# A change to a kernel

A Trainium2 kernel in raw Bass. Each change is traced through the code before it is run; then its result is given, and at the end why.

## The inputs

From the reference program:

~~~python
kernel_name = 'mk_flamingo_gated_d1_seqx_r8_75d11d'
~~~

The reference program's inputs, by name, type and shape:

~~~text
x: float32 [4, 512, 128]
ctx_1024: float32 [4, 77, 128]
mask_BxS2_bk0: bool [4, 77]
g_xattn: float32 [1]
g_ffn: float32 [1]
L0_xattn_W_Q: float32 [128, 128]
L0_xattn_b_Q: float32 [128]
L0_xattn_W_K: float32 [128, 128]
L0_xattn_b_K: float32 [128]
L0_xattn_W_V: float32 [128, 128]
L0_xattn_b_V: float32 [128]
L0_xattn_W_O: float32 [128, 128]
L0_xattn_b_O: float32 [128]
L0_ffn_Wr: float32 [128, 8]
L0_ffn_Wg: float32 [8, 128, 64]
L0_ffn_Wu: float32 [8, 128, 64]
L0_ffn_Wd: float32 [8, 64, 128]
L0_ffn_Sg: float32 [128, 128]
L0_ffn_Su: float32 [128, 128]
L0_ffn_Sd: float32 [128, 128]
L0_ffn_expert_bias: float32 [8]
~~~

## The kernel

This version passes the check below. Parts that the changes do not touch are left out, as marked.

~~~python
from contextlib import ExitStack
import concourse.bass as bass
from concourse import mybir
F32 = mybir.dt.float32
F32R = mybir.dt.float32r
U8 = mybir.dt.uint8
ALU = mybir.AluOpType
ACT = mybir.ActivationFunctionType
AX = mybir.AxisListType
P = 128
B = 4
S = 512
D = 128
NT = S // P
H = 16
DH = D // H
LK = 77
G = 4
HG = H // G
GR = HG * DH
# ... lines 21 to 24 left out
HALF = 2 * GK
NC = 5
CH = 2 * NC
GS = 436
E = 8
# ... lines 30 to 39 left out
MAXIMA = G * NT
# ... lines 41 to 43 left out
def kx_parts(half, c):
    parts = []
    if P * c < GK:
        parts.append((2 * half, 2 * half * GS + P * c))
    if P * c + chunk_rows(c) > GK:
# ... lines 49 to 66 stand in the diff
    return [b for b, at in enumerate(STEP[stage]) if at == step]
def max_due(step):
    pairs = []
    for b, (before, start, run) in enumerate(MAX_RUNS):
        if start <= step < start + len(run):
            done = before + sum(run[:step - start])
            pairs += [(b, n) for n in range(done, done + run[step - start])]
    return pairs[:(len(pairs) + 1) // 2], pairs[(len(pairs) + 1) // 2:]
# ... lines 75 to 90 stand in the diff
def ffn_chunk(n):
    b, k = n // FC, n % FC
    return b, (k - 1) % FC if b < B - 1 else k
def build(nc, x, ctx, mask, mask_t, g_att, g_ffn, w_q, b_q, b_qx, w_k, b_k, w_v, b_v, w_o, b_o,
          w_r, w_g, w_u, w_d, s_g, s_u, s_d, e_bias, out):
    with ExitStack() as stack:
        def sb(name, shape, dt=F32):
            return stack.enter_context(nc.sbuf_tensor(name, shape, dt))
        def ps(name):
            return stack.enter_context(nc.psum_tensor(name, [P, 512], F32))
        def sem(name):
            return stack.enter_context(nc.semaphore(name))
        X = sb("X", [P, B, NT, D])
        XR = sb("XR", [P, B, NT, D])
# ... lines 105 to 113 left out
        ID = sb("ID", [P, P])
        NEG_HALF = sb("NEG_HALF", [P, NT]); EULER = sb("EULER", [P, NT])
# ... lines 116 to 128 left out
        WRX = sb("WRX", [D, 2, E], F32R)
        WDG = sb("WDG", [P, FC, D])
        INV = sb("INV", [LK, B, LK]); RV = sb("RV", [LK, B])
        NV = sb("NV", [LK, B]); NV1 = sb("NV1", [LK, B]); RNV = sb("RNV", [LK, B])
        VC = sb("VC", [LK, B]); ALLM = sb("ALLM", [LK, B]); VE = sb("VE", [LK, B])
        AI = sb("AI", [LK, B, 2, LK])
# ... lines 135 to 140 stand in the diff
        KF = sb("KF", [KR, 2, G, LK]); KS = sb("KS", [KR, 2, G, LK], F32R)
        KX = sb("KX", [KR + MR, QB, G * GS], F32R)
        VF = sb("VF", [LK, 2, 2, D // 2])
        VRH = sb("VRH", [LK, 2, 4, D // 2], F32R); VRL = sb("VRL", [LK, 2, 2, D // 2], F32R)
        VBD = sb("VBD", [P, QB, NC, 2, P])
        MX = sb("MX", [P, B, NT, H])
        MHL = sb("MHL", [P, B, NT, G, 2, HG], F32R)
        MT = sb("MT", [2 * H, 2, S], F32R)
        PROB = sb("PROB", [P, PR, S])
        LD = sb("LD", [P, S]); RD = sb("RD", [P, S])
# ... lines 151 to 156 stand in the diff
        LG = sb("LG", [P, B, NT, E]); LG2 = sb("LG2", [P, B, NT, E])
        EQ = sb("EQ", [P, B, 2, NT, E]); CA = sb("CA", [P, B, 2, NT, E]); OH = sb("OH", [P, B, 2, NT, E])
        M12 = sb("M12", [P, B, 2, NT]); RK = sb("RK", [P, B, 2, NT])
        DM = sb("DM", [P, B, NT]); EX = sb("EX", [P, B, NT]); SM = sb("SM", [P, B, NT])
        W1 = sb("W1", [P, B, NT]); W2 = sb("W2", [P, B, NT])
        RA = sb("RA", [P, B, NT, E]); RB = sb("RB", [P, B, NT, E]); RW = sb("RW", [P, B, NT, E])
        RHL = sb("RHL", [P, B, NT, 2, E], F32R)
        RWT = sb("RWT", [2 * E, B, S], F32R)
        MT0, IND = RWT[:, B - 2:B], X2L[0:H].rearrange("p b s -> p (b s)")[:, S:S + HALF]
# ... lines 166 to 170 left out
        pre = ps("pre")
        post = ps("post")
        rw_bank, y_bank = acc[0], [pre, acc[1]]
        d_x = [sem(f"d_x{b}") for b in range(B)]
        d_mask = sem("d_mask"); d_ctx = sem("d_ctx"); d_att = sem("d_att"); d_ffn = sem("d_ffn")
        d_wq = sem("d_wq"); d_wk = sem("d_wk"); d_wv = sem("d_wv"); d_gate = sem("d_gate"); d_bq = sem("d_bq"); d_bq1 = sem("d_bq1")
        d_bk = sem("d_bk")
        d_q = [sem(f"d_q{b}") for b in range(B)]
        d_m = [sem(f"d_m{b}") for b in range(B)]
        d_out = [sem(f"d_out{b}") for b in range(B)]
        pool_step = sem("pool_step")
        const_ready = sem("const_ready")
        xb_ready = sem("xb_ready"); rs1_ready = sem("rs1_ready"); rs2_ready = sem("rs2_ready")
        ex_ready = sem("ex_ready"); wffn_ready = sem("wffn_ready")
        dve = sem("dve")
        prep = sem("prep")
        var1_ready = sem("var1_ready"); xn_ready = sem("xn_ready"); ql_ready = sem("ql_ready")
        ct_ready = sem("ct_ready"); ks_ready = sem("ks_ready"); vr_ready = sem("vr_ready")
        vbd_ready = sem("vbd_ready"); mhl_ready = sem("mhl_ready");
# ... lines 190 to 196 stand in the diff
        ct_done = sem("ct_done"); q0_done = sem("q0_done")
        tanh_ready = sem("tanh_ready"); ind_ready = sem("ind_ready")
        xnt_ready = sem("xnt_ready"); qh_ready = sem("qh_ready"); kx_ready = sem("kx_ready")
        exp_ready = sem("exp_ready"); ln_ready = sem("ln_ready"); rd_ready = sem("rd_ready")
        x2h_ready = sem("x2h_ready"); silu_ready = sem("silu_ready")
        filled = sem("filled")
        t1_done = sem("t1_done"); q_done = sem("q_done"); bo_done = sem("bo_done")
        s_done = sem("s_done"); pv_done = sem("pv_done");
        o_done = sem("o_done"); t2_done = sem("t2_done"); lg_done = sem("lg_done");
        gate_done = sem("gate_done"); rw_done = sem("rw_done"); y_chunk = sem("y_chunk"); y_done = sem("y_done")
# ... lines 207 to 212 stand in the diff
            return ap.rearrange("b (p t) d -> b p t d", t=NT)[b]
        def col(ap):
# ... lines 215 to 218 left out
        def _(sp):
            sp.dma_start(X[:, 0], tok(x, 0)).then_inc(d_x[0], 16)
            sp.dma_start(MASK8[:], mask.rearrange("(o b) k -> o b k", o=1).to_broadcast([LK, B, LK])).then_inc(d_mask, 16)
            sp.dma_start(MASKT[:], mask_t).then_inc(d_mask, 16)
            sp.dma_start(CTX[:], ctx.rearrange("b k d -> k b d")).then_inc(d_ctx, 16)
            sp.dma_start(X[:, 1], tok(x, 1)).then_inc(d_x[1], 16)
            sp.dma_start(WV[:], w_v).then_inc(d_wv, 16)
            sp.dma_start(BQ[:], col(b_q)).then_inc(d_bq1, 16)
            sp.dma_start(X[:, 2], tok(x, 2)).then_inc(d_x[2], 16)
            sp.dma_start(X[:, 3], tok(x, 3)).then_inc(d_x[3], 16)
            def send_q(b):
                if b >= QB:
                    sp.wait_ge(s_done, CH * (b - QB + 1))
                sp.wait_ge(qh_ready, b)
                for term, src in enumerate((QH, QH, QL)):
                    if src is QL:
                        sp.wait_ge(ql_ready, b)
                    for g in range(G):
                        rows = slice(GR * g, GR * g + GR)
                        sp.dma_start(QX[GR * term:GR * term + GR, b % QB, g, :].bitcast(F32),
                                     src[rows, b % 2, :].bitcast(F32)).then_inc(d_q[b], 16)
# ... lines 240 to 246 stand in the diff
            sp.dma_start(WGU[:, 0, 0:EC * P].rearrange("d (e f) -> d e f", e=E), w_g.rearrange("e d f -> d e f")).then_inc(d_ffn, 16)
            sp.dma_start(WGU[:, 1, 0:EC * P].rearrange("d (e f) -> d e f", e=E), w_u.rearrange("e d f -> d e f")).then_inc(d_ffn, 16)
            sp.dma_start(WGU[:, 0, EC * P:], s_g).then_inc(d_ffn, 16)
            sp.dma_start(WGU[:, 1, EC * P:], s_u).then_inc(d_ffn, 16)
            sp.dma_start(WD[:, 0:EC, :], w_d.rearrange("(c e) f d -> (e f) c d", c=EC)).then_inc(d_ffn, 16)
            sp.dma_start(WD[:, EC, :], s_d).then_inc(d_ffn, 16)
            sp.dma_start(WR[:], w_r).then_inc(d_ffn, 16)
            send_q(1)
# ... lines 255 to 261 stand in the diff
                sp.wait_ge(out_ready, b + 1)
                sp.dma_start(tok(out, b), OUT[:, b % 2]).then_inc(d_out[b], 16)
            for half in range(2):
                tiles = slice(NT // 2 * half, NT // 2 * (half + 1))
                sp.wait_ge(out_ready, B + half)
                sp.dma_start(tok(out, B - 1)[:, tiles], OUT[:, (B - 1) % 2, tiles]).then_inc(d_out[B - 1], 16)
            for b in range(B):
                sp.wait_ge(d_out[b], 32 if b == B - 1 else 16)
        @block.gpsimd
        def _(pool):
            steps = [0]
            def step(ins):
                steps[0] += 1
                ins.then_inc(pool_step, 1)
                pool.wait_ge(pool_step, steps[0])
            step(pool.memset(ID[:], 0.0))
            pool.affine_select(out=ID[:], in_=ID[:], compare_op=ALU.not_equal, fill=1.0, base=0,
                               pattern=[[-1, P]], channel_multiplier=1).then_inc(const_ready, 1)
            step(pool.memset(NEG_HALF[:], -0.5))
# ... lines 281 to 295 stand in the diff
            pool.affine_select(out=BD[:], in_=BD[:], compare_op=ALU.is_ge, fill=0.0, base=LK - 1,
                               pattern=[[-P, NC], [LK, H // 2], [0, DH]], channel_multiplier=-1).then_inc(const_ready, 2)
# ... lines 298 to 308 left out
            def residual_bias(b):
                pool.wait_ge(d_x[b], 16)
                pool.wait_ge(bias_ready, 1)
                pool.tensor_tensor(XR[:, b], X[:, b], BIAS[:].unsqueeze(1).to_broadcast([P, NT, D]), ALU.add).then_inc(xb_ready, 1)
# ... lines 313 to 316 left out
            pool.tensor_tensor(WRX[:, 1], WR[:], WRX[:, 0].bitcast(F32), ALU.subtract).then_inc(wffn_ready, 1)
            pool.tensor_tensor(WGUL[:], WGU[:], WGUH[:].bitcast(F32), ALU.subtract).then_inc(wffn_ready, 1)
# ... lines 319 to 327 stand in the diff
                    if b + 1 < B:
# ... lines 329 to 335 stand in the diff
        @block.scalar
        def _(act):
# ... lines 338 to 342 left out
            def repeated(wx, w):
                return act.activation(wx, w[:].rearrange("p (g r) -> p g r", g=G).unsqueeze(2).to_broadcast([D, G, TERMS, GR]), ACT.Copy)
            act.wait_ge(d_wq, 16)
# ... lines 346 to 351 stand in the diff
                    act.wait_ge(q0_done, G)
                if b == 3:
                    act.wait_ge(q_done, 1)
                act.activation(XNT[:, b % 2], pre[:], ACT.Copy).then_inc(xnt_ready, 1)
            def qh(b):
                act.wait_ge(q_done, b)
                if b >= 3:
                    act.wait_ge(d_q[b - 2], 16 * TERMS * G)
                act.activation(QH[:, b % 2], pre[:], ACT.Identity, bias=BQ[:]).then_inc(qh_ready, 1)
            def context_rows(pair):
                act.wait_ge(ct_done, pair + 1)
                act.activation(CT[:, 2 * pair:2 * pair + 2].rearrange("p b a k -> p (b a k)"), post[:, 0:4 * LK], ACT.Copy).then_inc(ct_ready, 1)
            def first_queries(g):
                act.wait_ge(q0_done, g + 1)
                act.activation(QX[0:KR, 0, g], Q0_BANK[g][0:KR, :], ACT.Identity, bias=BQX[:, g:g + 1]).then_inc(q0h_ready, 1)
            def indicator(s):
                act.activation(KX[KR:KR + MR, s].rearrange("p (g c) -> p g c", g=G)[:, :, 0:GK]
                               .rearrange("p g (h k) -> p g h k", h=HG),
                               MI[KR:KR + MR, :].unsqueeze(1).unsqueeze(3).to_broadcast([MR, G, HG, LK]),
                               ACT.Copy).then_inc(ind_ready, 1)
            def kx(b, heads=range(HG)):
# ... lines 373 to 375 left out
                for h in heads:
                    act.activation(KX[0:KR, b % QB].rearrange("p (g c) -> p g c", g=G)[:, :, LK * h:LK * h + LK],
                                   KS[:, b % 2].bitcast(F32), ACT.Copy, scale=MK[:, h:h + 1]).then_inc(kx_ready, 1)
            def exp(n):
                rows = chunk_rows(n % NC)
# ... lines 381 to 383 left out
                act.activation(PROB[0:rows, n % PR], sring[n % 2][0:rows, :], ACT.Exp, scale=DH ** -0.5).then_inc(exp_ready, 1)
            def inverse(b, half):
                n = 2 * b + half
                num, den = (slice(0, 64), slice(64, P)) if half == 0 else (slice(64, P), slice(0, 64))
# ... lines 388 to 391 left out
                    act.wait_ge(at_ready, n - 1)
                act.activation(RD[num], LD[num], ACT.Exp, scale=-1.0).then_inc(rd_ready, 1)
# ... lines 394 to 403 stand in the diff
            act.wait_ge(d_bq1, 16)
            qh(1)
# ... lines 406 to 408 left out
            act.activation(IND.rearrange("p (h k) -> p h k", k=LK), MIH[:].unsqueeze(2).to_broadcast([H, H // 2, LK]), ACT.Copy).then_inc(ind_ready, 1)
            indicator(1)
# ... lines 411 to 416 stand in the diff
                    act.wait_ge(drained, DRAIN[("up", n - 2)] + 1)
                act.activation(SL[:, n % 2], sring[n % 2][:], ACT.Silu).then_inc(silu_ready, 1)
            for now in range(CHUNKS + FFN):
# ... lines 420 to 423 left out
                for half in range(2):
                    for b in due(f"inverse{half}", now):
# ... lines 426 to 431 stand in the diff
                    qh(b)
                for b in range(1, B):
                    if 0 <= now - STEP["kx"][b] < HG // KX_BESIDE[b]:
                        first = KX_BESIDE[b] * (now - STEP["kx"][b])
# ... lines 436 to 443 stand in the diff
            def step(ins):
                steps[0] += 1
                ins.then_inc(dve, 1)
                v.wait_ge(dve, steps[0])
# ... lines 448 to 451 left out
            def stats(src, st, mv, b, ready):
# ... lines 453 to 455 left out
                for t in range(NT):
                    last = v.bn_aggr(mv[:, b, t], st[:, b, t])
                    if t < NT - 1:
                        mark(last)
                last.then_inc(ready, 1)
# ... lines 461 to 473 stand in the diff
                if b >= 3:
                    v.wait_ge(d_q[b - 2], 16 * TERMS * G)
                v.scalar_tensor_tensor(QL[:, b % 2], pre[:], BQ[:], QH[:, b % 2].bitcast(F32), ALU.add, ALU.subtract).then_inc(ql_ready, 1)
            def first_queries(g):
                lo = slice(2 * GR, KR)
                v.wait_ge(q0h_ready, g + 1)
                v.scalar_tensor_tensor(QX[lo, 0, g], Q0_BANK[g][lo, :], BQX[lo, g:g + 1], QX[lo, 0, g].bitcast(F32),
                                       ALU.add, ALU.subtract).then_inc(q0l_ready, 1)
            def full(use):
                v.wait_ge(filled, DRAIN[use] + 1)
                return dring[DRAIN[use] % 2]
            def keys_k(b):
                bank = full(("k", b))
                v.tensor_tensor(KF[:, b % 2], bank[0:KR, 0:GK].rearrange("p (g k) -> p g k", g=G),
                                BK[:].unsqueeze(2).to_broadcast([KR, G, LK]), ALU.add).then_inc(drained, 1)
                v.wait_ge(drained, DRAIN[("k", b)] + 1)
# ... lines 490 to 493 left out
                v.tensor_tensor(KS[lo, b % 2], KF[lo, b % 2], KS[lo, b % 2].bitcast(F32), ALU.subtract).then_inc(ks_ready, 1)
            def keys_v(b):
                bank = full(("v", b))
# ... lines 497 to 503 left out
            def keys_vr(b, i):
                bank = full(("vr", b, i))
# ... lines 506 to 508 left out
                v.tensor_tensor(VBD[:, b % QB, first:last].rearrange("p c a (t n) -> p c (a t) n", t=2),
                                bank[:, 0:(last - first) * 2 * P].rearrange("p (c q n) -> p c q n", q=4, n=P // 2),
                                BD[:, first:last].rearrange("p c h d -> p c (h d)").unsqueeze(2).to_broadcast([P, last - first, 4, P // 2]),
                                ALU.mult).then_inc(drained, 1)
            def maximum(b, n):
                bank = full(("mx", b, n))
                g, t = n // NT, n % NT
                v.tensor_reduce(MX[:, b, t, HG * g:HG * g + HG], bank[:, 0:GK].rearrange("p (h k) -> p h k", k=LK), AX.X, ALU.max).then_inc(drained, 1)
            def split_max(b):
                v.wait_ge(drained, DRAIN[("mx", b, MAXIMA - 1)] + 1)
                mx = MX[:, b].rearrange("p t (g r) -> p (t g) r", g=G)
                hl = MHL[:, b].rearrange("p t g m r -> p (t g) m r")
                step(v.tensor_scalar(hl[:, :, 0, :], mx, -1.0, None, ALU.mult))
                v.scalar_tensor_tensor(hl[:, :, 1, :], mx, -1.0, hl[:, :, 0, :].bitcast(F32), ALU.mult, ALU.subtract).then_inc(mhl_ready, 1)
            def split_first_max(half):
                v.wait_ge(drained, DRAIN[("mx", 0, MAXIMA // 2 * (half + 1) - 1)] + 1)
                groups = range(G // 2 * half, G // 2 * (half + 1))
                for g in groups:
                    m = mark(v.tensor_scalar(MHL[:, 0, :, g, 0], MX[:, 0, :, HG * g:HG * g + HG], -1.0, None, ALU.mult))
                v.wait_ge(dve, m)
# ... lines 529 to 542 stand in the diff
                if n < 2 * B - 1:
                    v.wait_ge(rd_ready, n + 1)
# ... lines 545 to 550 left out
                v.tensor_tensor(AT[num], acc[n % 2][num, :], RD[num], ALU.mult).then_inc(at_ready, 1)
            def residual(b):
                v.wait_ge(o_done, b + 1)
                v.wait_ge(xb_ready, b + 1)
# ... lines 555 to 567 stand in the diff
            def over_experts(a):
                return a.unsqueeze(2).to_broadcast([P, NT, E])
            def over_tiles(a):
                return a.unsqueeze(1).to_broadcast([P, NT, E])
            def pick(b, k, logits):
                step(v.tensor_reduce(M12[:, b, k], logits, AX.X, ALU.max))
                step(v.tensor_tensor(EQ[:, b, k], logits, over_experts(M12[:, b, k]), ALU.is_equal))
# ... lines 575 to 577 left out
            def logit_sum(b):
                v.wait_ge(lg_done, b + 1)
                v.tensor_reduce(LG2[:, b], post[:, 0:NT * 2 * E].rearrange("p (t m e) -> p t e m", t=NT, m=2), AX.X, ALU.add).then_inc(lg_ready, 1)
            def route_pick(b):
                v.wait_ge(lg_ready, b + 1)
# ... lines 583 to 587 left out
                v.tensor_tensor(DM[:, b], M12[:, b, 1], M12[:, b, 0], ALU.subtract).then_inc(dm_ready, 1)
            def route_weights(b):
# ... lines 590 to 597 left out
                v.tensor_tensor(RHL[:, b, :, 1], RW[:, b], RHL[:, b, :, 0].bitcast(F32), ALU.subtract).then_inc(rhl_ready, 1)
            def finish_rows(b):
# ... lines 600 to 602 left out
                bank = y_bank[b % 2]
                v.tensor_tensor(OUT[:, b % 2].rearrange("p t d -> p (t d)"), bank[:], XR[:, b].rearrange("p t d -> p (t d)"), ALU.add).then_inc(out_ready, 1)
            v.wait_ge(const_ready, CONST_ID)
            v.tensor_reduce(MK[:], ID[0:KR, 0:KR].rearrange("p (j h d) -> p h j d", j=TERMS, h=HG), AX.XY, ALU.add).then_inc(prep, 1)
            v.tensor_reduce(MI[KR:KR + MR], ID[KR:KR + MR, KR:KR + MR].rearrange("p (j h) -> p h j", h=HG), AX.X, ALU.add).then_inc(prep, 1)
            v.tensor_reduce(MIH[:].rearrange("p (g h) -> p g h", h=HG), ID[0:H, 0:H].rearrange("p (g j h) -> p g h j", h=HG, j=2), AX.X, ALU.add).then_inc(prep, 1)
            v.tensor_reduce(SELE0[:], ID[0:2 * E, 0:2 * E].rearrange("p (j e) -> p e j", j=2), AX.X, ALU.add).then_inc(prep, 1)
            v.tensor_copy(SEL[:], ID[0:LK, 0:LK].unsqueeze(1).to_broadcast([LK, 3, LK])).then_inc(prep, 1)
            v.wait_ge(prep, PREP_SELE0)
            v.tensor_copy(SELE[:], SELE0[:].unsqueeze(2).to_broadcast([2 * E, E, FE])).then_inc(prep, 1)
            ln1_stats(0)
            v.wait_ge(d_mask, 32)
            mark(v.tensor_scalar(VC[:], MASKT[:], -1.0, 1.0, ALU.mult, ALU.add))
# ... lines 616 to 622 stand in the diff
            mark(v.tensor_copy(AI[:, :, 1], ident))
            step(v.reciprocal(RNV[:], NV1[:]))
            step(v.tensor_tensor(RV[:], RNV[:], VC[:], ALU.mult))
            def mixing(b0, b1):
                for b in range(b0, b1):
                    mark_a = mark(v.scalar_tensor_tensor(AI[:, b, 0], ID[0:LK, 0:LK], VC[:, b:b + 1], ID[0:LK, 0:LK], ALU.mult, ALU.mult))
                v.wait_ge(dve, mark_a)
                for b in range(b0, b1):
                    last = v.scalar_tensor_tensor(AI[:, b, 0], INV[:, b], RV[:, b:b + 1], AI[:, b, 0], ALU.mult, ALU.add)
# ... lines 632 to 634 left out
            mixing(0, 2)
            ln1_stats(1)
# ... lines 637 to 643 stand in the diff
            for n in range(MAXIMA // 2):
                maximum(0, n)
                if n == 1:
# ... lines 647 to 653 stand in the diff
            v.wait_ge(const_ready, CONST_BD)
            def hidden(n):
                b, c = ffn_chunk(n)
                bank = full(("up", n))
# ... lines 658 to 664 left out
                if n == FFN - 1:
                    for at in (slice(0, S // 2), slice(S // 2, S)):
                        v.tensor_tensor(HID[:, n % HR, at], SL[:, n % 2, at], bank[:, at], ALU.mult).then_inc(last_hidden, 1)
                elif c == FC - 1:
                    v.tensor_tensor(HID[:, n % HR], SL[:, n % 2], bank[:], ALU.mult).then_inc(drained, 1)
                else:
                    v.wait_ge(rw_done, EC * b + c + 1)
                    v.tensor_tensor(AR[:, n % 2], SL[:, n % 2], rw_bank[:], ALU.mult).then_inc(ar_ready, 1)
                    v.wait_ge(ar_ready, EC * b + c + 1)
                    v.tensor_tensor(HID[:, n % HR], AR[:, n % 2], bank[:], ALU.mult).then_inc(drained, 1)
            for now in range(CHUNKS + FFN):
# ... lines 676 to 688 left out
                for b in due("ql", now):
                    ql(b)
                for _ in due("wo", now):
                    v.wait_ge(tanh_ready, 1)
                    v.wait_ge(d_att, 64)
                    v.tensor_scalar(WOG[:], WO[:], TG[:, 0:1], None, ALU.mult).then_inc(prep, 1)
                    v.tensor_copy(BVB[:], BV[:].to_broadcast([D, P])).then_inc(prep, 1)
# ... lines 696 to 706 stand in the diff
                    keys_v(b)
                for b, i in repeats_due(now):
# ... lines 709 to 730 stand in the diff
                    finish_rows((now - CHUNKS) // FC - 1)
            v.wait_ge(d_out[B - 3], 16)
            for half in range(2):
                v.wait_ge(y_done, B + half)
                tiles = slice(NT // 2 * half, NT // 2 * (half + 1))
                v.tensor_tensor(OUT[:, (B - 1) % 2, tiles], (y_bank[(B - 1) % 2], post)[half][:].rearrange("p (t d) -> p t d", t=NT)[:, tiles],
                                XR[:, B - 1, tiles], ALU.add).then_inc(out_ready, 1)
        @block.tensor
        def _(pe):
            def drained_bank(use):
                n = DRAIN[use]
# ... lines 742 to 763 stand in the diff
                last.then_inc(ct_done, 1)
            def first_queries(g):
                pe.matmul(Q0_BANK[g][0:KR, :], WQX[:, g].rearrange("p j r -> p (j r)"), XNT[:, 0], start=True, stop=True).then_inc(q0_done, 1)
            def keys_k(b):
                bank = drained_bank(("k", b))
                pe.wait_ge(ct_ready, b // 2 + 1)
# ... lines 770 to 772 left out
                last.then_inc(filled, 1)
            def keys_v(b):
                bank = drained_bank(("v", b))
                pe.matmul(bank[0:LK, 0:D], CT[:, b, 1], WV[:], start=True, stop=True).then_inc(filled, 1)
            def keys_vr(b, i):
                bank = drained_bank(("vr", b, i))
# ... lines 779 to 786 left out
                last.then_inc(filled, 1)
            def maximum(b, n):
                bank = drained_bank(("mx", b, n))
# ... lines 790 to 792 left out
                if b > 0 and n == 0:
                    pe.wait_ge(kx_ready, HG * (b + 1))
                    pe.wait_ge(d_q[b], 16 * TERMS * G)
# ... lines 796 to 813 stand in the diff
                rows = chunk_rows(c)
                if n >= 2:
                    pe.wait_ge(exp_ready, n - 1)
                parts = kx_parts(half, c)
                depth = KR if b == 0 else KR + MR
                for k, (g, at) in enumerate(parts):
                    last = pe.matmul(sring[n % 2][0:rows, :], KX[0:depth, b % QB, at:at + rows], QX[0:depth, b % QB, g],
# ... lines 821 to 827 stand in the diff
                b, i = n // CH, n % CH
                half, c = i // NC, i % NC
                rows = chunk_rows(c)
                if c == 0 and 2 * b + half >= 2:
                    pe.wait_ge(at_ready, 2 * b + half - 1)
                pe.wait_ge(exp_ready, n + 1)
                last = pe.matmul(acc[(2 * b + half) % 2][:], VBD[0:rows, b % QB, c, half], PROB[0:rows, n % PR],
                                 start=(c == 0), stop=(c == NC - 1))
# ... lines 836 to 852 stand in the diff
                    toks = slice(P * t, P * t + P)
                    at = 2 * E * t
                    pe.matmul(post[:, at:at + 2 * E], X2H[:, b, toks], WRX[:].rearrange("d m e -> d (m e)"), start=True, stop=False)
                    last = pe.matmul(post[:, at:at + E], X2L[:, b, toks], WRX[:, 0], start=False, stop=True)
# ... lines 857 to 866 stand in the diff
                    last = pe.matmul(bank[:], wt[:, w, at], xt[:, b], start=(k == 0), stop=(k == 2))
                last.then_inc(done, 1)
            def gate_up(n):
# ... lines 870 to 875 left out
                split_product(drained_bank(("up", n)), 1, c, b, filled)
                if c < EC:
                    m = EC * b + c
                    if m >= 1:
# ... lines 880 to 886 stand in the diff
                b, c = ffn_chunk(n)
                bank = y_bank[b % 2]
                if n < FFN - 1:
                    pe.wait_ge(drained, DRAIN[("up", n)] + 1)
                if k == 0 and b == 0:
# ... lines 892 to 899 stand in the diff
                for t in range(NT):
                    if n == FFN - 1 and t % (NT // 2) == 0:
                        pe.wait_ge(last_hidden, t // (NT // 2) + 1)
                    if b == B - 1 and t == NT // 2:
                        bank = post
                    last = pe.matmul(bank[:, D * t:D * t + D], HID[:, n % HR, P * t:P * t + P], WDG[:, c],
# ... lines 906 to 912 left out
            pe.wait_ge(xnt_ready, 1)
# ... lines 914 to 932 left out
            for now in range(CHUNKS + FFN + LAG):
                if now < CHUNKS:
                    if now % CH == 0:
                        pe.wait_ge(ind_ready, now // CH + 1)
                        if now > 0:
                            pe.wait_ge(d_m[now // CH], 16 * G)
# ... lines 939 to 946 left out
                for b in due("t1", now):
                    t1(b)
                for b in due("q", now):
                    q(b)
                for _ in due("context", now):
                    pe.wait_ge(prep, PREP_AI2)
# ... lines 953 to 959 stand in the diff
                for b in due("t2", now):
                    t2(b)
                for b in due("mt", now):
                    if b == 0:
                        first_max_rows(1)
# ... lines 965 to 1007 left out
~~~

## The check

Each version is built for the chip and then run in the instruction-level simulator with its race detector on. The run must end, and the outputs must be finite and agree with the reference within bounds. A version can fail by a data race, a semaphore race, a deadlock, NaN or inf, wrong values, a read of memory that it has not written, or a refusal by the build. The simulator fills memory that was never written with NaN and refuses most reads of bytes that still belong to an earlier tile.

## Change 1, to the kernel above

~~~diff
--- before.py
+++ after.py
@@ -49,18 +49,17 @@
         parts.append((2 * half + 1, 2 * half * GS + P + P * c))
     return parts
 STEP = {
-    "ln1_stats": [None, None, 0, 7], "ln1_apply": [None, None, 1, 9],
-    "t1": [None, None, 2, 12], "xnt": [None, None, 2, 12], "q": [None, None, 3, 13],
-    "qh": [None, None, 3, 13], "ql": [None, None, 4, 14],
-    "k": [None, None, 4, 14], "kx": [None, 1, 5, 15], "v": [None, 3, 6, 16], "vr": [0, 4, 7, 17],
-    "split_max": [3, 8, 17, 27], "mt": [3, 8, 17, 27],
+    "ln1_stats": [None, None, 0, 12], "ln1_apply": [None, None, 1, 13],
+    "t1": [None, None, 2, 14], "xnt": [None, None, 2, 14], "q": [None, None, 3, 15],
+    "qh": [None, None, 3, 15], "ql": [None, None, 4, 15],
+    "k": [None, None, 5, 14], "kx": [None, 1, 6, 15], "v": [None, 5, 10, 18], "vr": [0, 6, 11, 19],
+    "split_max": [3, 8, 17, 27], "mt": [3, 8, 17, 27], "mt_rows": [3, 8, 17, 27],
     "inverse0": [7, 17, 27, 37], "normalise0": [8, 18, 28, 38], "inverse1": [12, 22, 32, None], "normalise1": [13, 23, 33, 42],
     "project": [14, 24, 34, 44], "residual": [15, 25, 35, 45], "ln2": [17, 27, 37, 46], "t2": [18, 28, 38, 47],
-    "x2h": [18, 28, 38, 47], "x2l": [19, 29, 39, 47], "logits": [20, 30, 40, 48], "sum": [21, 31, 41, 48], "pick": [21, 31, 44, 49],
-    "weights": [24, 34, 47, 52], "rt": [26, 36, 49, 54],
-    "indicator": [8, 18],
-    "context": [1], "context_rows": [1],
-    "wo": [1], "bo": [3], "bias": [4],
+    "x2h": [18, 28, 38, 47], "x2l": [19, 29, 39, 47], "logits": [20, 30, 40, 48], "sum": [21, 31, 41, 48], "pick": [30, 32, 44, 49],
+    "weights": [32, 34, 47, 52], "rt": [34, 36, 49, 54], "rw_rows": [34, 36, 49, 54],
+    "context": [1], "context_rows": [1], "indicator": [8, 18],
+    "wo": [1], "bo": [4], "bias": [5],
 }
 KX_BESIDE = [None, 4, 1, 1]
 def due(stage, step):
@@ -75,16 +74,15 @@
 def repeats_due(step):
     return [(b, i) for b in range(B) for i in range(3) if STEP["vr"][b] is not None and STEP["vr"][b] + i == step]
 def drain_order():
-    order = [("k", 0)] + [("mx", 0, n) for n in range(MAXIMA // 2)] + [("first_mt",), ("k", 1), ("v", 0)]
+    order = [("k", 0)] + [("mx", 0, n) for n in range(MAXIMA // 2)] + [("k", 1), ("v", 0)]
     for step in range(CHUNKS + FFN):
         if step >= CHUNKS:
             order.append(("up", step - CHUNKS))
         early, late = max_due(step)
         order += [("mx", b, n) for b, n in early]
-        for stage in ("mt", "k", "v"):
+        for stage in ("k", "v"):
             order += [(stage, b) for b in due(stage, step)]
         order += [("vr", b, i) for b, i in repeats_due(step)]
-        order += [("rt", b) for b in due("rt", step)]
         order += [("mx", b, n) for b, n in late]
     return order
 DRAIN = {use: n for n, use in enumerate(drain_order())}
@@ -135,6 +133,7 @@
         CT = sb("CT", [D, B, 2, LK])
         ST1 = sb("ST1", [P, B, NT, 6]); MV1 = sb("MV1", [P, B, NT, 2])
         VE1 = sb("VE1", [P, B, NT]); RS1 = sb("RS1", [P, B, NT])
+        NM1 = sb("NM1", [P, B, NT]); MR1 = sb("MR1", [P, B, NT])
         XN = sb("XN", [P, 2, NT, D]); XNT = sb("XNT", [D, 2, S])
         QH = sb("QH", [D, 2, S], F32R); QL = sb("QL", [D, 2, S], F32R)
         QX = sb("QX", [KR + MR, QB, G, S], F32R)
@@ -151,6 +150,7 @@
         AT = sb("AT", [D, S])
         ST2 = sb("ST2", [P, B, NT, 6]); MV2 = sb("MV2", [P, B, NT, 2])
         VE2 = sb("VE2", [P, B, NT]); RS2 = sb("RS2", [P, B, NT])
+        NM2 = sb("NM2", [P, B, NT]); MR2 = sb("MR2", [P, B, NT])
         XN2 = sb("XN2", [P, NT, D])
         X2H = sb("X2H", [D, B, S], F32R); X2L = sb("X2L", [D, B, S], F32R)
         WQX = PROB[:, 0, 0:TERMS * D].rearrange("p (g j r) -> p g j r", g=G, j=TERMS)
@@ -190,7 +190,7 @@
         bias_ready = sem("bias_ready")
         drained = sem("drained")
         at_ready = sem("at_ready"); x1_ready = sem("x1_ready"); var2_ready = sem("var2_ready")
-        xn2_ready = sem("xn2_ready"); x2l_ready = sem("x2l_ready"); lg_ready = sem("lg_ready")
+        xn2_ready = sem("xn2_ready"); mt_done = sem("mt_done"); mt_ready = sem("mt_ready"); rt_done = sem("rt_done"); rwt_ready = sem("rwt_ready"); x2l_ready = sem("x2l_ready"); lg_ready = sem("lg_ready")
         dm_ready = sem("dm_ready"); rhl_ready = sem("rhl_ready")
         ar_ready = sem("ar_ready"); out_ready = sem("out_ready")
         wqx_ready = sem("wqx_ready"); q0h_ready = sem("q0h_ready"); q0l_ready = sem("q0l_ready")
@@ -207,6 +207,7 @@
         last_hidden = sem("last_hidden")
         PREP_MK, PREP_MI, PREP_MIH, PREP_SELE0, PREP_SEL, PREP_SELE, PREP_AI, PREP_AI2, PREP_WO, PREP_BVB = range(1, 11)
         CONST_ID, CONST_PAD, CONST_BD, CONST_RANK = 1, 2, 4, 5
+        RT_BANK = [pre, pre, post, post]
         Q0_BANK = [sring[0], sring[1], acc[0], acc[1]]
         block = stack.enter_context(nc.Block())
         def tok(ap, b):
@@ -240,7 +241,7 @@
             def send_max(b):
                 if b >= QB:
                     sp.wait_ge(s_done, CH * (b - QB + 1))
-                sp.wait_ge(drained, DRAIN[("mt", b)] + 1)
+                sp.wait_ge(mt_ready, b + 2)
                 for g in range(G):
                     sp.dma_start(QX[KR:KR + MR, b % QB, g, :].bitcast(F32),
                                  MT[MR * g:MR * g + MR, b % 2, :].bitcast(F32)).then_inc(d_m[b], 16)
@@ -255,7 +256,7 @@
             for now in range(CHUNKS):
                 for b in due("q", now):
                     send_q(b)
-                for b in due("mt", now):
+                for b in due("mt_rows", now):
                     if b > 0:
                         send_max(b)
             for b in range(B - 1):
@@ -281,15 +282,17 @@
             step(pool.memset(EULER[:], 2.718281828459045))
             for term in range(TERMS):
                 pool.dma_start(BK[GR * term:GR * term + GR, :], b_k).then_inc(d_bk, 16)
-            def rstd(mv, ve, rs, b, ready):
+            def rstd(mv, ve, nm, mr, rs, b, ready):
                 step(pool.tensor_scalar(ve[:, b], mv[:, b, :, 1], EPS, None, ALU.add))
-                pool.tensor_tensor(rs[:, b], ve[:, b], NEG_HALF[:], ALU.pow).then_inc(ready, 1)
+                step(pool.tensor_scalar(nm[:, b], mv[:, b, :, 0], -1.0, None, ALU.mult))
+                step(pool.tensor_tensor(rs[:, b], ve[:, b], NEG_HALF[:], ALU.pow))
+                pool.tensor_tensor(mr[:, b], nm[:, b], rs[:, b], ALU.mult).then_inc(ready, 1)
             pool.wait_ge(var1_ready, 1)
-            rstd(MV1, VE1, RS1, 0, rs1_ready)
+            rstd(MV1, VE1, NM1, MR1, RS1, 0, rs1_ready)
             pad = KX[:].rearrange("p s (g c) -> p (s g) c", g=G)[:, :, GK:GS]
             pool.memset(pad.bitcast(F32), 0.0).then_inc(const_ready, 1)
             pool.wait_ge(var1_ready, 2)
-            rstd(MV1, VE1, RS1, 1, rs1_ready)
+            rstd(MV1, VE1, NM1, MR1, RS1, 1, rs1_ready)
             step(pool.memset(BD[:], 1.0))
             step(pool.affine_select(out=BD[:], in_=BD[:], compare_op=ALU.is_ge, fill=0.0, base=0,
                                     pattern=[[P, NC], [-LK, H // 2], [0, DH]], channel_multiplier=1))
@@ -319,9 +322,9 @@
             pool.wait_ge(tanh_ready, 1)
             pool.tensor_scalar(WDG[:], WD[:], TG[:, 1:2], None, ALU.mult).then_inc(wffn_ready, 1)
             pool.wait_ge(var1_ready, 3)
-            rstd(MV1, VE1, RS1, 2, rs1_ready)
+            rstd(MV1, VE1, NM1, MR1, RS1, 2, rs1_ready)
             pool.wait_ge(var1_ready, 4)
-            rstd(MV1, VE1, RS1, 3, rs1_ready)
+            rstd(MV1, VE1, NM1, MR1, RS1, 3, rs1_ready)
             residual_bias(0)
             for now in range(CHUNKS + FFN):
                 for b in due("project", now):
@@ -329,7 +332,7 @@
                         residual_bias(b + 1)
                 for b in due("residual", now):
                     pool.wait_ge(var2_ready, b + 1)
-                    rstd(MV2, VE2, RS2, b, rs2_ready)
+                    rstd(MV2, VE2, NM2, MR2, RS2, b, rs2_ready)
                 for b in due("pick", now):
                     pool.wait_ge(dm_ready, b + 1)
                     pool.tensor_tensor(EX[:, b], EULER[:], DM[:, b], ALU.pow).then_inc(ex_ready, 1)
@@ -346,6 +349,29 @@
             repeated(WQX, WQ).then_inc(wqx_ready, 1)
             act.wait_ge(d_wk, 16)
             repeated(WKX[:], WK).then_inc(wqx_ready, 1)
+            def ln1_apply(b):
+                act.wait_ge(rs1_ready, b + 1)
+                if b >= 2:
+                    act.wait_ge(t1_done, b - 1)
+                for t in range(NT):
+                    act.activation(XN[:, b % 2, t], X[:, b, t], ACT.Identity, bias=MR1[:, b, t:t + 1], scale=RS1[:, b, t:t + 1]).then_inc(xn_ready, 1)
+            def ln2_apply(b):
+                act.wait_ge(rs2_ready, b + 1)
+                if b >= 1:
+                    act.wait_ge(t2_done, b)
+                for t in range(NT):
+                    act.activation(XN2[:, t], XR[:, b, t], ACT.Identity, bias=MR2[:, b, t:t + 1], scale=RS2[:, b, t:t + 1]).then_inc(xn2_ready, 1)
+            def first_max_rows(half):
+                act.wait_ge(mt_done, half + 1)
+                act.activation(MT0[:, half], post[0:H, :], ACT.Copy).then_inc(mt_ready, 1)
+            def max_rows(b):
+                act.wait_ge(mt_done, b + 2)
+                if b == 3:
+                    act.wait_ge(d_m[1], 16 * G)
+                act.activation(MT[:, b % 2], pre[0:2 * H, :], ACT.Copy).then_inc(mt_ready, 1)
+            def routing_rows(b):
+                act.wait_ge(rt_done, b + 1)
+                act.activation(RWT[:, b], RT_BANK[b][0:2 * E, :], ACT.Copy).then_inc(rwt_ready, 1)
             def xnt(b):
                 act.wait_ge(t1_done, b + 1)
                 if b == 2:
@@ -394,10 +420,13 @@
             def x2h(b):
                 act.wait_ge(t2_done, b + 1)
                 act.activation(X2H[:, b], post[:], ACT.Copy).then_inc(x2h_ready, 1)
+            act.wait_ge(d_x[0], 16)
+            ln1_apply(0)
             xnt(0)
             act.wait_ge(d_bq, 48)
             first_queries(0)
             context_rows(0)
+            ln1_apply(1)
             first_queries(1)
             xnt(1)
             kx(0)
@@ -411,6 +440,7 @@
             act.wait_ge(d_gate, 32)
             act.activation(TG[:], GATES[:], ACT.Tanh).then_inc(tanh_ready, 1)
             nc.scalar.preload_act_table_set("natural_log_exp_and_others")
+            first_max_rows(0)
             def silu(n):
                 act.wait_ge(gate_done, n + 1)
                 if n >= 2:
@@ -426,6 +456,8 @@
                         inverse(b, half)
                 for _ in due("context_rows", now):
                     context_rows(1)
+                for b in due("ln1_apply", now):
+                    ln1_apply(b)
                 for b in due("xnt", now):
                     xnt(b)
                 for b in due("qh", now):
@@ -436,8 +468,17 @@
                         kx(b, range(first, first + KX_BESIDE[b]))
                 for i in due("indicator", now):
                     indicator((i + 2) % QB)
+                for b in due("ln2", now):
+                    ln2_apply(b)
                 for b in due("x2h", now):
                     x2h(b)
+                for b in due("mt_rows", now):
+                    if b == 0:
+                        first_max_rows(1)
+                    else:
+                        max_rows(b)
+                for b in due("rw_rows", now):
+                    routing_rows(b)
         @block.vector
         def _(v):
             steps = [0]
@@ -461,13 +502,6 @@
             def ln1_stats(b):
                 v.wait_ge(d_x[b], 16)
                 stats(X, ST1, MV1, b, var1_ready)
-            def ln1_apply(b):
-                v.wait_ge(rs1_ready, b + 1)
-                if b >= 2:
-                    v.wait_ge(t1_done, b - 1)
-                for t in range(NT):
-                    v.tensor_scalar(XN[:, b % 2, t], X[:, b, t], MV1[:, b, t, 0:1], RS1[:, b, t:t + 1],
-                                    ALU.subtract, ALU.mult).then_inc(xn_ready, 1)
             def ql(b):
                 v.wait_ge(q_done, b)
                 v.wait_ge(qh_ready, b)
@@ -529,14 +563,6 @@
                 for g in groups:
                     v.scalar_tensor_tensor(MHL[:, 0, :, g, 1], MX[:, 0, :, HG * g:HG * g + HG], -1.0, MHL[:, 0, :, g, 0].bitcast(F32),
                                            ALU.mult, ALU.subtract).then_inc(mhl_ready, 1)
-            def first_max_rows(half):
-                bank = full(("mt", 0) if half else ("first_mt",))
-                v.tensor_copy(MT0[:, half], bank[0:H, :]).then_inc(drained, 1)
-            def max_rows(b):
-                bank = full(("mt", b))
-                if b == 3:
-                    v.wait_ge(d_m[1], 16 * G)
-                v.tensor_copy(MT[:, b % 2], bank[0:2 * H, :]).then_inc(drained, 1)
             def normalise(b, half):
                 n = 2 * b + half
                 num, den = (slice(0, 64), slice(64, P)) if half == 0 else (slice(64, P), slice(0, 64))
@@ -555,13 +581,6 @@
                 v.tensor_tensor(XR[:, b].rearrange("p t d -> p (t d)"), post[:], XR[:, b].rearrange("p t d -> p (t d)"), ALU.add).then_inc(x1_ready, 1)
                 v.wait_ge(x1_ready, b + 1)
                 stats(XR, ST2, MV2, b, var2_ready)
-            def ln2_apply(b):
-                v.wait_ge(rs2_ready, b + 1)
-                if b >= 1:
-                    v.wait_ge(t2_done, b)
-                for t in range(NT):
-                    v.tensor_scalar(XN2[:, t], XR[:, b, t], MV2[:, b, t, 0:1], RS2[:, b, t:t + 1],
-                                    ALU.subtract, ALU.mult).then_inc(xn2_ready, 1)
             def x2l(b):
                 v.wait_ge(x2h_ready, b + 1)
                 v.tensor_tensor(X2L[:, b], post[:], X2H[:, b].bitcast(F32), ALU.subtract).then_inc(x2l_ready, 1)
@@ -616,7 +635,6 @@
             step(v.tensor_copy(INV[:], MASK8[:]))
             step(v.tensor_reduce(NV[:], INV[:], AX.X, ALU.add))
             step(v.tensor_scalar(NV1[:], NV[:], -1.0, float(LK), ALU.mult, ALU.add))
-            ln1_apply(0)
             mark(v.tensor_scalar(ALLM[:], NV1[:], 0.0, None, ALU.is_equal))
             step(v.tensor_scalar(NV1[:], NV1[:], 1.0, None, ALU.max))
             ident = ID[0:LK, 0:LK].unsqueeze(1).to_broadcast([LK, B, LK])
@@ -637,7 +655,6 @@
             mixing(2, B)
             mark(v.tensor_tensor(VE[:], VC[:], ALLM[:], ALU.add))
             first_queries(0)
-            ln1_apply(1)
             v.wait_ge(d_bk, 48)
             keys_k(0)
             first_queries(1)
@@ -647,7 +664,6 @@
                     ql(1)
             split_first_max(0)
             first_queries(2)
-            first_max_rows(0)
             first_queries(3)
             keys_k(1)
             keys_v(0)
@@ -696,11 +712,6 @@
                 for _ in due("bias", now):
                     v.wait_ge(bo_done, 1)
                     v.scalar_tensor_tensor(BIAS[:], BO[:], TG[:, 0:1], post[:, 0:D], ALU.mult, ALU.add).then_inc(bias_ready, 1)
-                for b in due("mt", now):
-                    if b == 0:
-                        first_max_rows(1)
-                    else:
-                        max_rows(b)
                 for b in due("k", now):
                     keys_k(b)
                 for b in due("v", now):
@@ -709,22 +720,16 @@
                     keys_vr(b, i)
                 for b in due("residual", now):
                     residual(b)
-                for b in due("ln2", now):
-                    ln2_apply(b)
                 for b in due("x2l", now):
                     x2l(b)
                 for b in due("ln1_stats", now):
                     ln1_stats(b)
-                for b in due("ln1_apply", now):
-                    ln1_apply(b)
                 for b in due("sum", now):
                     logit_sum(b)
                 for b in due("pick", now):
                     route_pick(b)
                 for b in due("weights", now):
                     route_weights(b)
-                for b in due("rt", now):
-                    v.tensor_copy(RWT[:, b], full(("rt", b))[0:2 * E, :]).then_inc(drained, 1)
                 for b, n in late:
                     maximum(b, n)
                 if now > CHUNKS + FC and (now - CHUNKS) % FC == LAG:
@@ -742,22 +747,23 @@
                 if n >= 2:
                     pe.wait_ge(drained, n - 1)
                 return dring[n % 2]
+            readers = {"pre": [], "post": []}
+            def claim(bank, *read):
+                for signal, count in readers[bank]:
+                    pe.wait_ge(signal, count)
+                readers[bank] = read
             def t1(b):
                 pe.wait_ge(xn_ready, NT * (b + 1))
-                if b == 1:
-                    pe.wait_ge(xnt_ready, 1)
-                if b >= 2:
-                    pe.wait_ge(qh_ready, b - 1)
-                    pe.wait_ge(ql_ready, b - 1)
+                claim("pre", (xnt_ready, b + 1))
                 for t in range(NT):
                     last = pe.transpose(pre[:, P * t:P * t + P], XN[:, b % 2, t], ID[:])
                 last.then_inc(t1_done, 1)
             def q(b):
                 pe.wait_ge(xnt_ready, b + 1)
+                claim("pre", (qh_ready, b), (ql_ready, b))
                 pe.matmul(pre[:], WQ[:], XNT[:, b % 2], start=True, stop=True).then_inc(q_done, 1)
             def context(pair):
-                if pair > 0:
-                    pe.wait_ge(ct_ready, pair)
+                claim("post", (ct_ready, pair + 1))
                 for b in (2 * pair, 2 * pair + 1):
                     at = 2 * LK * (b - 2 * pair)
                     last = pe.matmul(post[:, at:at + 2 * LK], CTX[:, b], AI[:, b].rearrange("p a k -> p (a k)"), start=True, stop=True)
@@ -796,18 +802,18 @@
                 pe.matmul(bank[:, 0:GK], QX[0:KR, b % QB, g, P * t:P * t + P], KX[0:KR, b % QB, GS * g:GS * g + GK],
                           start=True, stop=True).then_inc(filled, 1)
             def first_max_rows(half):
-                bank = drained_bank(("mt", 0) if half else ("first_mt",))
+                claim("post", (mt_ready, half + 1))
                 pe.wait_ge(mhl_ready, G // 2 * (half + 1))
                 for t in range(NT):
                     rows = MHL[:, 0, t, G // 2 * half:G // 2 * (half + 1)].rearrange("p g m r -> p (g m r)")
-                    last = pe.transpose(bank[0:H, P * t:P * t + P], rows.bitcast(F32), ID[:])
-                last.then_inc(filled, 1)
+                    last = pe.transpose(post[0:H, P * t:P * t + P], rows.bitcast(F32), ID[:])
+                last.then_inc(mt_done, 1)
             def max_rows(b):
-                bank = drained_bank(("mt", b))
+                claim("pre", (mt_ready, b + 2))
                 pe.wait_ge(mhl_ready, G + b)
                 for t in range(NT):
-                    last = pe.transpose(bank[0:2 * H, P * t:P * t + P], MHL[:, b, t].rearrange("p g m r -> p (g m r)").bitcast(F32), ID[:])
-                last.then_inc(filled, 1)
+                    last = pe.transpose(pre[0:2 * H, P * t:P * t + P], MHL[:, b, t].rearrange("p g m r -> p (g m r)").bitcast(F32), ID[:])
+                last.then_inc(mt_done, 1)
             def scores(n):
                 b, i = n // CH, n % CH
                 half, c = i // NC, i % NC
@@ -821,7 +827,7 @@
                                      start=(k == 0), stop=(b > 0 and k == len(parts) - 1))
                 if b == 0:
                     if c == 0:
-                        pe.wait_ge(drained, DRAIN[("mt", 0) if half else ("first_mt",)] + 1)
+                        pe.wait_ge(mt_ready, half + 1)
                     last = pe.matmul(sring[n % 2][0:rows, :], IND[:, P * c:P * c + rows], MT0[:, half], start=False, stop=True)
                 last.then_inc(s_done, 1)
             def weigh(n):
@@ -836,17 +842,19 @@
                 last.then_inc(pv_done, 1)
             def project(b):
                 pe.wait_ge(at_ready, 2 * b + 2)
-                pe.wait_ge(*((lg_ready, b) if b >= 1 else (bias_ready, 1)))
+                claim("post", (x1_ready, b + 1))
                 for t in range(NT):
                     last = pe.matmul(post[:, D * t:D * t + D], AT[:, P * t:P * t + P], WOG[:], start=True, stop=True)
                 last.then_inc(o_done, 1)
             def t2(b):
                 pe.wait_ge(xn2_ready, NT * (b + 1))
+                claim("post", (x2h_ready, b + 1), (x2l_ready, b + 1))
                 for t in range(NT):
                     last = pe.transpose(post[:, P * t:P * t + P], XN2[:, t], ID[:])
                 last.then_inc(t2_done, 1)
             def logits(b):
                 pe.wait_ge(x2l_ready, b + 1)
+                claim("post", (lg_ready, b + 1))
                 if b == 0:
                     pe.wait_ge(wffn_ready, 3)
                 for t in range(NT):
@@ -857,10 +865,10 @@
                 last.then_inc(lg_done, 1)
             def routing_rows(b):
                 pe.wait_ge(rhl_ready, b + 1)
-                bank = drained_bank(("rt", b))
-                for t in range(NT):
-                    last = pe.transpose(bank[0:2 * E, P * t:P * t + P], RHL[:, b, t].rearrange("p m e -> p (m e)").bitcast(F32), ID[:])
-                last.then_inc(filled, 1)
+                claim("pre" if b < 2 else "post", (rwt_ready, b + 1))
+                for t in range(NT):
+                    last = pe.transpose(RT_BANK[b][0:2 * E, P * t:P * t + P], RHL[:, b, t].rearrange("p m e -> p (m e)").bitcast(F32), ID[:])
+                last.then_inc(rt_done, 1)
             def split_product(bank, w, c, b, done):
                 at = slice(P * c, P * c + P)
                 for k, (wt, xt) in enumerate(((WGUH, X2H), (WGUH, X2L), (WGUL, X2H))):
@@ -880,7 +888,7 @@
                         pe.wait_ge(ar_ready, m)
                     else:
                         pe.wait_ge(at_ready, 2 * B - 1)
-                    pe.wait_ge(drained, DRAIN[("rt", b)] + 1)
+                    pe.wait_ge(rwt_ready, b + 1)
                     pe.matmul(rw_bank[:], SELE[:, 2 * c:2 * c + 2].rearrange("p e f -> p (e f)"), RWT[:, b], start=True, stop=True).then_inc(rw_done, 1)
             def down(n):
                 b, k = n // FC, n % FC
@@ -892,8 +900,10 @@
                     pe.wait_ge(wffn_ready, 5)
                 if k == 0 and b == 1:
                     pe.wait_ge(at_ready, 2 * B)
+                if k == 0 and b == 0:
+                    claim("pre")
                 if k == 0 and b == B - 1:
-                    pe.wait_ge(lg_ready, B)
+                    claim("post")
                 first, final = ((0,), (NT - 1,)) if b < B - 1 else ((0, NT // 2), (NT // 2 - 1, NT - 1))
                 if k == 0 and b >= 2:
                     pe.wait_ge(out_ready, b - 1)
@@ -953,7 +963,7 @@
                     context(1)
                 for _ in due("bo", now):
                     pe.wait_ge(prep, PREP_BVB)
-                    pe.wait_ge(ct_ready, 2)
+                    claim("post", (bias_ready, 1))
                     pe.matmul(post[:, 0:D], BVB[:], WOG[:], start=True, stop=True).then_inc(bo_done, 1)
                 for b in due("project", now):
                     project(b)
~~~

### Trace

1. The diff, in order.
- `STEP`: LN1 of batch 3 moves to 12 and 13, its t1/q to 14 and 15. Steps for k, kx, v, vr, pick, weights, rt, bo and bias shift, and `mt_rows` and `rw_rows` appear.
- `drain_order`: `first_mt`, `mt` and `rt` leave the `dring` sequence.
- New SBUF: NM1, MR1, NM2, MR2, 64 bytes each per partition. New semaphores: `mt_done`, `mt_ready`, `rt_done`, `rwt_ready`. New `RT_BANK`.
- SP: `send_max` waits on `mt_ready`.
- Pool: `rstd` also forms minus mean times rstd.
- Scalar: takes LN1 and LN2 application and the MT0, MT and RWT copies.
- Vector: loses those blocks.
- PE: `claim` replaces hand waits on `pre` and `post`; max and routing transposes move to those banks.

2. Arithmetic and legality. The old form was (x - mean) * rs. The new one is `ACT.Identity` with `scale=RS1`, `bias=MR1`, where `nm = -mean` and `mr = nm*rs`. The Trainium skill's "ScalarE: Activation LUTs" gives func(scale*in + bias) with [128,1] operands, so the value is the same apart from rounding. Pool touches only SBUF. The scalar engine reads `pre` and `post` in fp32 and writes SBUF. Legal.

3. Are RS and MR ordered? In `rstd`, ve, nm and rs each go through `step`, which waits on `pool_step`; only then is `mr` issued, with the ready increment. Observing `rs1_ready >= b+1` therefore covers RS1 and MR1. The mean comes from the same `bn_aggr` results as the variance, under the same `var1_ready`. For X[:, 1], the scalar engine has no direct d_x wait, but the vector waits `d_x[1]` in `ln1_stats(1)`, then var1_ready, then Pool, then rs1_ready: a chain. XR follows x1_ready, var2_ready, rs2_ready.

4. Can XN be overwritten early? XN has two slots. `ln1_apply(2)` waits `t1_done >= 1`, so t1(0) has read slot 0; batch 3 waits 2. PE waits `xn_ready` 4, 8, 12, 16, with four increments per batch. XN2: batch b waits `t2_done >= b`. Closed by those waits.

5. Does the drain order still match? Preamble DRAIN: k0, eight maxima, k1, v0. The vector runs keys_k(0), maxima 0 to 7, keys_k(1), keys_v(0). In a loop step the order is up, early maxima, k, v, vr, late maxima; the printed vector calls k, v, vr, late agree. Only the vector increments `drained` in the printed code, and removed copies and removed entries correspond one for one. Parity follows from `DRAIN[use] % 2`.

6. Bank `pre` on PE.
- t1(0): no readers, sets (xnt_ready,1). t1(1) waits 1 and sets 2.
- q(1) waits 2, sets qh 1 and ql 1. t1(2) at step 2 waits both.
- q(2) at 3 sets qh 2, ql 2. max_rows(1) at 8 waits these, sets mt_ready 3.
- t1(3) at 14 waits mt_ready 3. q(3) at 15 waits xnt_ready 4, sets qh 3, ql 3.
- max_rows(2) at 17 waits them, sets 4; max_rows(3) at 27 sets 5.
- routing rows 0 and 1 at 34 and 36 wait mt_ready 5, then rwt_ready 1.
- down for b=0 starts after step 40 with `claim("pre")`, waiting rwt_ready 2.
Every reader is waited for before the next writer, and the vector's `ql` waits `qh_ready` before it reads after scalar's `qh`, so no two engines meet in the bank.

7. Bank `post`.
- context(0) sets ct 1; first_max_rows(0) waits it and sets mt 1.
- context(1) at step 1 waits mt 1, sets ct 2. first_max_rows(1) at 3 waits ct 2, sets mt 2. bo at 4 waits mt 2, sets bias 1.
- project(0) at 14 waits bias 1, sets x1 1; t2(0) waits it, sets x2h and x2l 1; logits(0) waits both, sets lg 1; project(1) at 24 waits lg 1.
- End: logits(3) at 48 sets lg 4; routing 2 at 49 waits it, sets rwt 3; routing 3 at 54 waits 3, sets 4; `claim("post")` at batch 3's first down chunk waits rwt 4.
`post` becomes an output bank only for the second half of batch 3, after this claim.

8. Semaphore counts. `mt_done` and `mt_ready` rise 1, 2 for the first halves, then b+2. `send_max(1)` waits 3, which is max_rows(1). `scores` waits half+1. MT slot 1 is reused at b=3 after `d_m[1] >= 64`. Each signal has one incrementing engine. `rwt_ready >= b+1` precedes each `rw_bank` matmul.

9. Does the moved work make a cycle in the preamble? Scalar `ln1_apply(0)` needs vector stats(0) and Pool rstd(0); neither waits on scalar. `ln1_apply(1)` follows first_queries(0) and context_rows(0); the latter needs mixing(0,2), after which the vector runs stats(1) before its own first_queries(0). Pool's rstd(1) then proceeds. `first_max_rows(0)` on scalar comes after kx(0), qh(1) and the indicators, so PE and the vector have their scalar inputs for the first maxima. The remaining PE preamble order is left out.

10. Cycles in the loop.
- Step 1: scalar waits rs1_ready 3; vector stats(2) is at step 0, and Pool's last printed wait before it is `tanh_ready`, met in the scalar preamble. Some Pool lines are left out.
- Step 3: vector splits, PE transposes, scalar copies at its end; scores(5) needs mt_ready 2, while scalar has only needed earlier scores.
- Step 13: rs1_ready 4 comes from stats(3) at 12; Pool's `residual_bias(0)` now runs later but needs only `d_x[0]` and bias (step 5), and serves residual(0) at 15.
- Step 15: q(3), qh(3) and ql(3) share a step. PE issues q, scalar qh, vector ql; q(3) waits only for xnt 4, from step 14.
- Step 54: scalar takes silu(14), then RWT 3; PE does gate_up(14), routing 3, and needs rwt 4 only with batch 3's chunks from 55 on.
No loop closes.

11. Delayed keys. k(2) at 5 gives KS before kx(2) at 6 to 9; v(2) at 10 precedes vr at 11 to 13, before batch 2's scores at 20. v(1) at 5 and vr at 6 to 8 precede batch 1. v(3) at 18, vr 19 to 21, precede 30. The start of batch 2's maxima (`MAX_RUNS`) is left out; even at step 9 `maximum` waits `kx_ready`, and scalar's step 9 asks nothing of those maxima. Batch 3's q at 15 precedes its keys' last kx at 18, and `d_q[3]` guards its read.

12. Aliases and late routing. MT0 is RWT[:, 2:4]. Scalar writes RWT[:, 2] after rt_done 3, long after PE's batch 0 scores in program order, and matmuls complete in order. pick(0) at 30, weights at 32, rt at 34 stay in order, and pick(1) at 32 comes before weights(0) on the vector; Pool forms EX at its own pick steps 30 and 32. Sum(0) at 21 is unmoved, so `post` is freed on time.

13. Weighing. No fault found. The riskiest new access is scalar's read of `post` in the first-max copy beside context and bo; the `claim` chain `mt_ready` 1, `ct_ready` 2, `mt_ready` 2 closes it. What is left is a cycle through the unprinted preamble or Pool waits. The forecast is that this version should pass.

Verdict before the run: it passes the check (chance of passing: 83 in 100).

### Result

The version passed the check.

## Why change 1 passed

A near version deadlocked:

~~~text
DeadlockException: Deadlock detected!
simulate(): machine quiescent with 13 timeline(s) still parked — deadlock:
  Core 0: DVE waits for PE, PE waits for DVE.
  Core 0: DVE is stuck at I-793 (TensorReduce, kernel.py:550): filled (Sem175) is 24 and must be >= 25. PE I-1521 (Matmult, kernel.py:802) would add 1, but comes 6 instructions after I-1513, where PE is stuck; 79 more instructions would add to it.
  Core 0: PE is stuck at I-1513 (EventSemaphore, just before kernel.py:809): bias_ready (Sem144) is 0 and must be >= 1. DVE I-802 (TensorScalarPtr, kernel.py:714) would add 1, but comes 5 instructions after I-793, where DVE is stuck.
[cut]
~~~

From that version to this one:

~~~diff
--- before.py
+++ after.py
@@ -60,5 +60,5 @@
     "weights": [32, 34, 47, 52], "rt": [34, 36, 49, 54], "rw_rows": [34, 36, 49, 54],
     "context": [1], "context_rows": [1], "indicator": [8, 18],
-    "wo": [1], "bo": [3], "bias": [4],
+    "wo": [1], "bo": [4], "bias": [5],
 }
 KX_BESIDE = [None, 4, 1, 1]
~~~

The tightest place is step 3 on the `post` bank. In the PE loop the `bo` block stands before `first_max_rows(1)`. Each `claim` waits for the readers that the previous claim of that bank registered.

In the near version `"bo": [3]` put both in one step. `claim("post", (bias_ready, 1))` registered the vector's bias read, so `claim("post", (mt_ready, half + 1))` had to wait for `bias_ready`. The vector raises that only at step 4, behind its queued maxima. PE parks just before the max transposes with `bias_ready` 0. DVE parks at a maximum's TensorReduce with `filled` 24 of 25, and the matmul that would supply the 25th stands behind the parked wait. Neither engine can pass.

With `"bo": [4]` and `"bias": [5]`, `first_max_rows(1)` claims `post` first, and its claim waits only for `ct_ready` 2, from scalar's step 1 copy. `bo` then waits for `mt_ready` 2, which needs the vector's half-1 `split_first_max` and scalar's copy, both step 3 work. The vector's bias read comes a step after the matmul that feeds it.

The rule comes from the code (in-order queues and the `claim` list) and the message confirms it.

On a chip. No chip run of this version is shown, and a pass in the simulator leaves that open.

The trace in hindsight. The forecast was right. Step 7 decided it: "first_max_rows(1) at 3 waits ct 2, sets mt 2. bo at 4 waits mt 2, sets bias 1." Recounted, that is the order the near version lacked, and step 13 names the same chain as the riskiest. The trace did not remark that `bo` precedes the max transposes within a step, which is why the one-step shift matters. Steps 9, 10 and 11 rested partly on left-out PE preamble, Pool and `MAX_RUNS` lines; the pass settles their open doubt about a cycle in the simulator.

To carry over. When hand waits on a shared PSUM bank become a list of the last claim's readers, write the claims in the PE's real order within each step, and check that each inherited reader can finish without work queued behind that claim.
